# A change to a kernel

A Trainium2 kernel in Tile for eight cores. Each change is traced through the code before it is run; then its result is given, and at the end why.

## The kernel

This version passes the check below. Lines that stand in the diff are not repeated here, as marked.

~~~python
# ... lines 1 to 16 stand in the diff
    out = outs[0]
    from contextlib import ExitStack
    es = ExitStack()
    with es:
        cst = es.enter_context(tc.sbuf_pool(name="cst", bufs=1))
        wk = es.enter_context(tc.sbuf_pool(name="wk", bufs=2))
        sm = es.enter_context(tc.sbuf_pool(name="sm", bufs=4))
# ... lines 24 to 40 stand in the diff
            wn[n] = w
# ... lines 42 to 63 stand in the diff
            SP.dma_start(out=gk[:, :, k, :], in_=ins[f"L0_xattn_{n}_kernel"][:, :].rearrange("(c p) h -> p c h", p=128))
# ... lines 65 to 131 stand in the diff
        wT = {}
        def w_trans(n, e):
            w = cst.tile([128, 2, 256], BF, name="t" + n)
            transpose4([wn[n][:, ob, ib * 128:(ib + 1) * 128] for ib in range(2) for ob in range(2)], w[:], e)
# ... lines 136 to 155 stand in the diff
                t = b * 2 + q
# ... lines 157 to 172 stand in the diff
                    t = g * 2 + q
                    for ib in range(2):
                        c0 = q * 256 + ib * 128
# ... lines 176 to 288 stand in the diff
            for sb in range(2):
                reg = gp[:, sb * 8:(sb + 1) * 8]
                s0 = c0 + sb * 128
                for c in range(6):
                    src = cT if c < 4 else x1T
                    T.matmul(reg, lhsT=src[:, c % 2, s0:s0 + 128], rhs=gk[:, (c + 2) % 6, :, :].rearrange("p a h -> p (a h)"),
                             start=(c == 0), stop=False)
                T.matmul(reg, lhsT=ones[:, :128], rhs=gbr[:], start=False, stop=True)
# ... lines 297 to 302 stand in the diff
            S.activation(ee[:], af[:], AF.Exp, scale=-1.0)
            ll = sm.tile([128, 2, 4], F32, name="ll", tag="ll")
# ... lines 305 to 316 stand in the diff
            M = sm.tile([4, 256], BF, name="M", tag="M")
# ... lines 318 to 396 stand in the diff
            m1 = sm.tile([128, 1], F32, name="fm1", tag="fm1")
            V.tensor_scalar(m1[:], mx[:], 1e-5, 1.0 / 127.0, op0=OP.max, op1=OP.mult)
            sc = sm.tile([128, 1], F32, name="fsc", tag="fsc")
            V.reciprocal(sc[:], m1[:])
# ... lines 401 to 414 stand in the diff
                for k, n in enumerate(("w_gate", "w_up")):
# ... lines 416 to 426 stand in the diff
            V.tensor_scalar(m2[:], mu[:], kp[:], 1e-5, op0=OP.mult, op1=OP.max)
            m3 = sm.tile([128, 1], F32, name="m3", tag="m3")
            V.tensor_scalar(m3[:], m2[:], 1.0 / 127.0, None, op0=OP.mult)
            r3 = sm.tile([128, 1], F32, name="r3", tag="r3")
# ... lines 431 to 470 stand in the diff
~~~

## The check

Each version is built for the chip and then run in the instruction-level simulator with its race detector on. The run must end, and the outputs must be finite and agree with the reference within bounds. A version can fail by a data race, a semaphore race, a deadlock, NaN or inf, wrong values, a read of memory that it has not written, or a refusal by the build. The simulator fills memory that was never written with NaN and refuses most reads of bytes that still belong to an earlier tile. Tile gives a tile its slot at its first write; tiles of one tag take their slots in the order in which the code first writes them, while other ready work may be reordered; a deadlock over slots is found when the kernel is built.

## Change 1, to the kernel above

~~~diff
--- before.py
+++ after.py
@@ -1,16 +1,39 @@
 from concourse import bass, mybir
-from concourse.masks import make_identity
 AF = mybir.ActivationFunctionType
 OP = mybir.AluOpType
 AX = mybir.AxisListType
 BF = mybir.dt.bfloat16
 F16 = mybir.dt.float16
 F32 = mybir.dt.float32
+U16 = mybir.dt.uint16
 CORES = ("core_a", "core_b", "hbm")
 MAGIC = 1536.0
-SHIFT = 40.0
+SHIFT = 50.0
 def input_shard_spec():
     return {"x": (CORES, None, None), "ctx_1024": (CORES, None, None)}
+def chain(*gens):
+    for g in gens:
+        yield from g
+def weave(*lanes):
+    lanes = [list(l) for l in lanes]
+    while lanes:
+        for l in list(lanes):
+            for _ in range(l[1]):
+                try:
+                    next(l[0])
+                except StopIteration:
+                    lanes.remove(l)
+                    break
+def lead(main, *others):
+    others = [list(o) for o in others]
+    for _ in main:
+        for o in list(others):
+            for _ in range(o[1]):
+                try:
+                    next(o[0])
+                except StopIteration:
+                    others.remove(o)
+                    break
 def kernel(tc, ins, outs):
     nc = tc.nc
     V, S, G, T, SP = nc.vector, nc.scalar, nc.gpsimd, nc.tensor, nc.sync
@@ -24,17 +47,18 @@
         ps = es.enter_context(tc.psum_pool(name="ps", bufs=2))
         def big():
             return ps.tile([128, 1024], F32, tag="big", name="big")
-        def acc():
-            return ps.tile([128, 512], F32, tag="acc", name="acc")
+        def acc(dt=F32):
+            return ps.tile([128, 512 if dt == F32 else 1024], dt, tag="acc", name="acc", bufs=3)
         def obank():
-            return ps.tile([128, 512], F32, tag="ob", name="ob")
-        def trt(dt=BF):
-            return ps.tile([128, 1024], dt, tag="acc", name="tr")
-        S.preload_act_table_set("natural_log_exp_and_others")
+            return ps.tile([128, 512], F32, tag="ob", name="ob", bufs=1)
+        yo = cst.tile([128, 4, 256], BF, name="yo")
+        every = [cst.tile([128, 8, 256], BF, name=f"every{t}") for t in range(4)]
+        cc = es.enter_context(tc.collective(replica_groups=[list(range(8))], shared_outs=[e[:] for e in every], sems=4))
+        es.enter_context(tc.manual_schedule(engines={V.engine, S.engine, T.engine, G.engine}))
         xt = cst.tile([128, 4, 256], BF, name="xt")
         SP.dma_start(out=xt[:], in_=ins["x"][:, :, :].rearrange("b (t p) d -> p (b t) d", p=128))
         wn = {}
-        row = {}
+        wrow = {}
         def load_w(n, e):
             w = cst.tile([128, 2, 256], BF, name="n" + n)
             e.dma_start(out=w[:], in_=ins["L0_attn_" + n][:, :].rearrange("(o p) i -> p o i", p=128))
@@ -42,22 +66,35 @@
         def load_row(n, e):
             r = cst.tile([1, 256], BF, name="r" + n)
             e.dma_start(out=r[:], in_=ins["L0_attn_" + n][:].rearrange("(o d) -> o d", o=1))
-            row[n] = r
+            wrow[n] = r
         load_w("Wq", S)
         load_w("Wk", SP)
-        load_row("bq", G)
-        load_row("bk", G)
+        bqk = cst.tile([4, 128], BF, name="bqk")
+        S.dma_start(out=bqk[0:2, :], in_=ins["L0_attn_bq"][:].rearrange("(o d) -> o d", o=2))
+        SP.dma_start(out=bqk[2:4, :], in_=ins["L0_attn_bk"][:].rearrange("(o d) -> o d", o=2))
+        S.preload_act_table_set("natural_log_exp_and_others")
         load_w("Wv", S)
-        load_row("bv", G)
         hank = cst.tile([128, 16, 384], BF, name="hank")
         pb = ins["L0_attn_pos_bias"][:, :]
-        for g in range(4):
+        def load_hank(g):
             src = bass.AP(pb.tensor, pb.offset + g * 4 * 1023, [[1, 128], [1023, 4], [1, 384]])
             SP.dma_start(out=hank[:, g * 4:(g + 1) * 4, :], in_=src)
-        load_w("Wo", SP)
-        load_row("bo", G)
+        load_row("bv", SP)
+        load_hank(0)
+        load_hank(1)
+        load_hank(2)
         cx = cst.tile([128, 4, 256], BF, name="cx")
         SP.dma_start(out=cx[:], in_=ins["ctx_1024"][:, :, :].rearrange("b (t p) d -> p (b t) d", p=128))
+        load_hank(3)
+        fwn = {}
+        def load_ffn(n):
+            shp = [128, 8, 256] if n != "w_down" else [128, 2, 1024]
+            w = cst.tile(shp, BF, name="n" + n)
+            SP.dma_start(out=w[:], in_=ins["L0_ffn_" + n][:, :].rearrange("(o p) i -> p o i", p=128))
+            fwn[n] = w
+        load_ffn("w_gate")
+        load_w("Wo", SP)
+        load_row("bo", SP)
         gk = cst.tile([128, 6, 2, 4], BF, name="gk")
         gbr = cst.tile([1, 8], BF, name="gbr")
         for k, n in enumerate(("igate", "fgate")):
@@ -65,67 +102,65 @@
             SP.dma_start(out=gbr[:, k * 4:(k + 1) * 4], in_=ins[f"L0_xattn_{n}_bias"][:].rearrange("(o h) -> o h", o=1))
         osr = cst.tile([1, 256], BF, name="osr")
         SP.dma_start(out=osr[:], in_=ins["L0_xattn_outnorm_scale"][:].rearrange("(o d) -> o d", o=1))
-        fwn = {}
-        for n in ("w_gate", "w_up"):
-            w = cst.tile([128, 8, 256], BF, name="n" + n)
-            SP.dma_start(out=w[:], in_=ins["L0_ffn_" + n][:, :].rearrange("(o p) i -> p o i", p=128))
-            fwn[n] = w
-        w = cst.tile([128, 2, 1024], BF, name="nw_down")
-        SP.dma_start(out=w[:], in_=ins["L0_ffn_w_down"][:, :].rearrange("(o p) i -> p o i", p=128))
-        fwn["w_down"] = w
-        def band(t, n, op, fill, base, pat, cm, init=0.0):
+        load_ffn("w_up")
+        load_ffn("w_down")
+        def band(t, op, fill, base, pat, cm, init=0.0):
             G.memset(t, init)
             G.affine_select(out=t, in_=t, compare_op=op, fill=fill, base=base, pattern=pat, channel_multiplier=cm)
         ident = cst.tile([128, 128], BF, name="ident")
-        band(ident[:], 128, OP.not_equal, 1.0, 0, [[-1, 128]], 1)
-        ones = cst.tile([1, 512], BF, name="ones")
-        V.memset(ones[:], 1.0)
+        band(ident[:], OP.not_equal, 1.0, 0, [[-1, 128]], 1)
         anti = cst.tile([128, 128], BF, name="anti")
-        band(anti[:], 128, OP.not_equal, 1.0, -127, [[1, 128]], 1)
-        hmask = cst.tile([128, 2, 1], F32, name="hmask")
+        band(anti[:], OP.not_equal, 1.0, -127, [[1, 128]], 1)
+        hmask = cst.tile([128, 2], F32, name="hmask")
         idv = ident[:, :].rearrange("p (a e c) -> p a e c", e=2, c=16)
         for e in range(2):
-            V.tensor_reduce(hmask[:, e, :], idv[:, :, e, :], axis=AX.XY, op=OP.add)
+            V.tensor_reduce(hmask[:, e:e + 1], idv[:, :, e, :], axis=AX.XY, op=OP.add)
         shift = cst.tile([128, 1], F32, name="shift")
         V.memset(shift[:], -SHIFT)
         magic = cst.tile([128, 1], F32, name="magic")
         V.memset(magic[:], MAGIC)
+        mmagic = cst.tile([128, 1], F32, name="mmagic")
+        V.memset(mmagic[:], -MAGIC)
+        ones = cst.tile([1, 128], BF, name="ones")
+        V.memset(ones[:], 1.0)
         Va = cst.tile([128, 4, 16, 17], BF, name="Va")
         V.memset(Va[:], 1.0)
         Ca = cst.tile([128, 4, 4, 65], BF, name="Ca")
-        V.memset(Ca[:], 1.0)
         mhalf = cst.tile([128, 8], F32, name="mhalf")
-        V.memset(mhalf[:], -0.5)
         onesf = cst.tile([128, 128], F32, name="onesf")
-        V.memset(onesf[:], 1.0)
         onesb = cst.tile([128, 1], BF, name="onesb")
-        V.memset(onesb[:], 1.0)
         identh = cst.tile([128, 128], F16, name="identh")
-        G.tensor_copy(identh[:], ident[:])
         identf = cst.tile([128, 128], F32, name="identf")
-        G.tensor_copy(identf[:], ident[:])
         cmask = cst.tile([128, 128], BF, name="cmask")
-        band(cmask[:], 128, OP.is_ge, 1e30, 0, [[1, 128]], -1)
         triu = cst.tile([128, 128], F32, name="triu")
-        band(triu[:], 128, OP.is_ge, 0.0, 0, [[1, 128]], -1, init=1.0)
         selp = cst.tile([4, 4, 128], BF, name="selp")
-        band(selp[:], 128, OP.not_equal, 1.0, 0, [[-1, 4], [0, 128]], 1)
         cen = cst.tile([128, 128], BF, name="cen")
-        V.memset(cen[:], 0.0)
-        for k in range(2):
-            V.memset(cen[k * 64:(k + 1) * 64, k * 64:(k + 1) * 64], -1.0 / 64)
-        V.tensor_tensor(cen[:], cen[:], ident[:], op=OP.add)
+        def late_consts():
+            G.memset(Ca[:], 1.0)
+            G.memset(mhalf[:], -0.5)
+            G.memset(onesf[:], 1.0)
+            G.memset(onesb[:], 1.0)
+            G.tensor_copy(identh[:], ident[:])
+            G.tensor_copy(identf[:], ident[:])
+            band(cmask[:], OP.is_ge, 1e30, 0, [[1, 128]], -1)
+            band(triu[:], OP.is_ge, 0.0, 0, [[1, 128]], -1, init=1.0)
+            band(selp[:], OP.not_equal, 1.0, 0, [[-1, 4], [0, 128]], 1)
+            G.memset(cen[:], 0.0)
+            for k in range(2):
+                G.memset(cen[k * 64:(k + 1) * 64, k * 64:(k + 1) * 64], -1.0 / 64)
+            G.tensor_tensor(cen[:], cen[:], ident[:], op=OP.add)
         def evac(dst, src, eng):
             if eng is S:
                 S.copy(dst, src)
             else:
                 eng.tensor_copy(dst, src)
         def transpose4(src_blocks, dst, eng):
-            t = trt()
+            t = acc(BF)
             n = len(src_blocks)
             for i, sblk in enumerate(src_blocks):
                 T.transpose(t[:, i * 128:(i + 1) * 128], sblk, ident[:])
             evac(dst, t[:, :n * 128].rearrange("p (a b) -> p a b", b=dst.shape[-1]), eng)
+        late_consts()
         xT = cst.tile([128, 2, 512], BF, name="xT")
         for ib in range(2):
             transpose4([xt[:, t, ib * 128:(ib + 1) * 128] for t in range(4)], xT[:, ib:ib + 1, :], V if ib else S)
@@ -136,20 +171,27 @@
             wT[n] = w
         w_trans("Wq", V)
         w_trans("Wk", S)
+        bt = acc(BF)
+        T.transpose(bt[:, 0:4], bqk[:, :], ident[:4, :4])
+        bcol = cst.tile([128, 4], F32, name="bcol")
+        V.tensor_copy(bcol[:], bt[:, 0:4])
+        bq4 = cst.tile([128, 2], F32, name="bq4")
+        V.tensor_scalar(bq4[:], bcol[:, 0:2], 0.25, None, op0=OP.mult)
+        bk1 = cst.tile([128, 2], F32, name="bk1")
+        V.tensor_scalar(bk1[:], bcol[:, 2:4], hmask[:, 1:2], None, op0=OP.mult)
         QT = cst.tile([128, 2, 512], BF, name="QT")
         KT = cst.tile([128, 2, 2, 512], BF, name="KT")
-        def qk_proj(db):
+        def q_proj(db):
             a = acc()
             for ib in range(2):
-                T.matmul(a[:], lhsT=wT["Wq"][:, ib, db * 128:(db + 1) * 128], rhs=xT[:, ib, :], start=(ib == 0), stop=False)
-            T.matmul(a[:], lhsT=row["bq"][:, db * 128:(db + 1) * 128], rhs=ones[:], start=False, stop=True)
-            S.activation(QT[:, db, :], a[:], AF.Copy, scale=0.25)
+                T.matmul(a[:], lhsT=wT["Wq"][:, ib, db * 128:(db + 1) * 128], rhs=xT[:, ib, :], start=(ib == 0), stop=(ib == 1))
+            S.activation(QT[:, db, :], a[:], AF.Identity, scale=0.25, bias=bq4[:, db:db + 1])
+        def k_proj(db):
             a = acc()
             for ib in range(2):
-                T.matmul(a[:], lhsT=wT["Wk"][:, ib, db * 128:(db + 1) * 128], rhs=xT[:, ib, :], start=(ib == 0), stop=False)
-            T.matmul(a[:], lhsT=row["bk"][:, db * 128:(db + 1) * 128], rhs=ones[:], start=False, stop=True)
-            V.tensor_scalar(KT[:, 0, db, :], a[:], hmask[:, 0, :], None, op0=OP.mult)
-            V.tensor_scalar(KT[:, 1, db, :], a[:], hmask[:, 1, :], None, op0=OP.mult)
+                T.matmul(a[:], lhsT=wT["Wk"][:, ib, db * 128:(db + 1) * 128], rhs=xT[:, ib, :], start=(ib == 0), stop=(ib == 1))
+            V.tensor_scalar(KT[:, 0, db, :], a[:], bcol[:, 2 + db:3 + db], hmask[:, 0:1], op0=OP.add, op1=OP.mult)
+            S.activation(KT[:, 1, db, :], a[:], AF.Identity, scale=hmask[:, 1:2], bias=bk1[:, db:db + 1])
         def v_proj(b):
             a = acc()
             for q in range(2):
@@ -157,16 +199,16 @@
                 reg = a[:, q * 256:(q + 1) * 256]
                 for ib in range(2):
                     T.matmul(reg, lhsT=xT[:, ib, t * 128:(t + 1) * 128], rhs=wT["Wv"][:, ib, :], start=(ib == 0), stop=False)
-                T.matmul(reg, lhsT=ones[:, :128], rhs=row["bv"][:], start=False, stop=True)
+                T.matmul(reg, lhsT=ones[:, :128], rhs=wrow["bv"][:], start=False, stop=True)
             V.tensor_copy(Va[:, b * 2:b * 2 + 2, :, 0:16], a[:].rearrange("p (t h d) -> p t h d", d=16, t=2))
-        qk_proj(0)
-        w_trans("Wv", V)
-        v_proj(0)
+        q_proj(0)
+        k_proj(0)
         cT = cst.tile([128, 2, 512], BF, name="cT")
         osb = cst.tile([128, 256], F32, name="osb")
         def ctx_setup():
             for ib in range(2):
                 transpose4([cx[:, t, ib * 128:(ib + 1) * 128] for t in range(4)], cT[:, ib:ib + 1, :], V)
+                yield
             for g in range(2):
                 a = acc()
                 for q in range(2):
@@ -176,113 +218,161 @@
                         T.matmul(a[:, c0:c0 + 128], lhsT=cT[:, ib, t * 128:(t + 1) * 128], rhs=cen[:], start=True, stop=True,
                                  skip_group_check=True)
                 V.tensor_copy(Ca[:, g * 2:g * 2 + 2, :, 0:64], a[:].rearrange("p (t h d) -> p t h d", d=64, t=2))
+                yield
             a = acc()
             T.matmul(a[:, :256], lhsT=ones[:, :128], rhs=osr[:], start=True, stop=True)
             V.tensor_copy(osb[:], a[:, :256])
+            yield
         wqT = {}
         wmean = {}
-        def ffn_weights():
-            for n in ("w_gate", "w_up", "w_down"):
-                wf = fwn[n]
-                flat = wf[:, :, :].rearrange("p a b -> p (a b)")
-                ab = wk.tile([128, 2048], BF, name="ab", tag="ab", bufs=1)
-                V.tensor_scalar(ab[:].bitcast(mybir.dt.uint16), flat.bitcast(mybir.dt.uint16), 0x7FFF, None, op0=OP.bitwise_and)
-                a = acc()
-                for c in range(16):
-                    T.matmul(a[:, 0:1], lhsT=ab[:, c * 128:(c + 1) * 128], rhs=onesb[:, 0:1], start=(c == 0), stop=(c == 15))
-                cs = sm.tile([128, 1], F32, name="wcs")
-                V.tensor_copy(cs[:], a[:, 0:1])
-                T.matmul(a[:, 4:5], lhsT=onesf[:], rhs=cs[:], start=True, stop=True)
-                m = cst.tile([128, 1], F32, name="m" + n)
-                V.tensor_scalar(m[:], a[:, 4:5], 1.0 / 262144.0, 1e-5, op0=OP.mult, op1=OP.max)
-                sc = cst.tile([128, 1], F32, name="s" + n)
-                V.reciprocal(sc[:], m[:])
-                r16 = wk.tile([128, 2048], F16, name="r16", tag="r16", bufs=1)
-                G.tensor_scalar(r16[:], flat, sc[:], MAGIC, op0=OP.mult, op1=OP.add)
-                r17 = wk.tile([128, 2048], F16, name="r17", tag="r17", bufs=1)
-                G.tensor_scalar(r17[:], r16[:], MAGIC + 1, MAGIC - 1, op0=OP.min, op1=OP.max)
-                nb = 2 if n != "w_down" else 8
-                wt = cst.tile([128, nb, 2048 // nb], BF, name="q" + n)
-                wtf = wt[:, :, :].rearrange("p a b -> p (a b)")
-                for g in range(2):
-                    t = trt(F16)
-                    for j in range(8):
-                        if n != "w_down":
-                            c0 = j * 256 + g * 128
-                        else:
-                            ib, ob = divmod(g * 8 + j, 2)
-                            c0 = ob * 1024 + ib * 128
-                        T.transpose(t[:, j * 128:(j + 1) * 128], r17[:, c0:c0 + 128], identh[:])
-                    V.tensor_scalar(wtf[:, g * 1024:(g + 1) * 1024], t[:], -MAGIC, None, op0=OP.add)
-                wqT[n] = wt
-                wmean[n] = m
+        r17s = {}
+        def ffn_scale(n):
+            flat = fwn[n][:, :, :].rearrange("p a b -> p (a b)")
+            ab = wk.tile([128, 2048], BF, name="ab", tag="ab", bufs=1)
+            V.tensor_scalar(ab[:].bitcast(U16), flat.bitcast(U16), 0x7FFF, None, op0=OP.bitwise_and)
+            yield
+            a = acc()
+            for c in range(16):
+                T.matmul(a[:, 0:1], lhsT=ab[:, c * 128:(c + 1) * 128], rhs=onesb[:, 0:1], start=(c == 0), stop=(c == 15))
+            cs = sm.tile([128, 1], F32, name="wcs")
+            V.tensor_copy(cs[:], a[:, 0:1])
+            yield
+            a = acc()
+            T.matmul(a[:, 4:5], lhsT=onesf[:], rhs=cs[:], start=True, stop=True)
+            m = cst.tile([128, 1], F32, name="m" + n)
+            V.tensor_scalar(m[:], a[:, 4:5], 1.0 / 262144.0, 1e-5, op0=OP.mult, op1=OP.max)
+            sc = cst.tile([128, 1], F32, name="s" + n)
+            V.reciprocal(sc[:], m[:])
+            wmean[n] = m
+            yield
+            r17 = cst.tile([128, 2048], F16, name="q16" + n)
+            for q in range(4):
+                c = slice(q * 512, (q + 1) * 512)
+                r16 = wk.tile([128, 512], F16, name="r16", tag="r16")
+                G.tensor_scalar(r16[:], flat[:, c], sc[:], MAGIC, op0=OP.mult, op1=OP.add)
+                G.tensor_scalar(r17[:, c], r16[:], MAGIC - 1, MAGIC + 1, op0=OP.max, op1=OP.min)
+                yield
+            r17s[n] = r17
+        def ffn_trans(n, e):
+            r17 = r17s[n]
+            nb = 2 if n != "w_down" else 8
+            wt = cst.tile([128, nb, 2048 // nb], BF, name="q" + n)
+            wtf = wt[:, :, :].rearrange("p a b -> p (a b)")
+            for g in range(2):
+                t = acc(F16)
+                for j in range(8):
+                    if n != "w_down":
+                        c0 = j * 256 + g * 128
+                    else:
+                        ib, ob = divmod(g * 8 + j, 2)
+                        c0 = ob * 1024 + ib * 128
+                    T.transpose(t[:, j * 128:(j + 1) * 128], r17[:, c0:c0 + 128], identh[:])
+                dst = wtf[:, g * 1024:(g + 1) * 1024]
+                if e[g] is S:
+                    S.activation(dst, t[:], AF.Identity, bias=mmagic[:])
+                else:
+                    V.tensor_scalar(dst, t[:], -MAGIC, None, op0=OP.add)
+                yield
+            wqT[n] = wt
         def rstd(var, eps, n):
             ve = sm.tile([128, n], F32, name="ve", tag=f"ve{n}")
             V.tensor_scalar(ve[:], var, eps, None, op0=OP.add)
             rs = sm.tile([128, n], F32, name="rs", tag=f"rs{n}")
             G.tensor_tensor(rs[:], ve[:], mhalf[:, :n], op=OP.pow)
             return rs
-        def layernorm(dst, src):
+        def layernorm(dst, src, e):
             st = sm.tile([128, 6], F32, name="st", tag="st")
             V.bn_stats(st[:], src)
             mv = sm.tile([128, 2], F32, name="mv", tag="mv")
             V.bn_aggr(mv[:], st[:])
             rs = rstd(mv[:, 1:2], 1e-5, 1)
-            V.tensor_scalar(dst, src, mv[:, 0:1], rs[:], op0=OP.subtract, op1=OP.mult)
+            yield
+            if e is S:
+                nb = sm.tile([128, 1], F32, name="nb", tag="nb")
+                V.scalar_tensor_tensor(nb[:], mv[:, 0:1], -1.0, rs[:], op0=OP.mult, op1=OP.mult)
+                S.activation(dst, src, AF.Identity, scale=rs[:], bias=nb[:])
+            else:
+                V.tensor_scalar(dst, src, mv[:, 0:1], rs[:], op0=OP.subtract, op1=OP.mult)
         x1 = cst.tile([128, 4, 256], BF, name="x1")
         x1T = cst.tile([128, 2, 512], BF, name="x1T")
         x2 = cst.tile([128, 4, 256], F32, name="x2")
-        yo = cst.tile([128, 4, 256], BF, name="yo")
-        def attn_core(b, hooks={}):
-            Op = [obank(), obank()]
-            for hp in range(8):
+        lall = cst.tile([128, 4, 16], F32, name="lall")
+        oTs = {}
+        PAIRS = [(hb + a, hb + a + 2) for hb in (0, 8) for a in (0, 1, 4, 5)]
+        def attn(b):
+            Os = {}
+            pend = []
+            def scores(i):
                 s = big()
-                for k in range(2):
-                    h = hp * 2 + k
-                    reg = s[:, k * 512:(k + 1) * 512]
+                for k, h in enumerate(PAIRS[i]):
                     for kb in range(2):
                         c0 = 128 - 128 * kb
-                        T.matmul(reg[:, kb * 256:(kb + 1) * 256], lhsT=anti[:], rhs=hank[:, h, c0:c0 + 256],
+                        T.matmul(s[:, k * 512 + kb * 256:k * 512 + kb * 256 + 256], lhsT=anti[:], rhs=hank[:, h, c0:c0 + 256],
                                  start=(kb == 0), stop=False, skip_group_check=True)
-                for k in range(2):
-                    h = hp * 2 + k
-                    reg = s[:, k * 512:(k + 1) * 512]
-                    db, st, e = h // 8, (h % 8) // 2, h % 2
-                    for kb in range(2):
+                for kb in range(2):
+                    for k, h in enumerate(PAIRS[i]):
+                        db, st, e = h // 8, (h % 8) // 2, h % 2
                         k0 = b * 256 + kb * 128
-                        T.matmul(reg[:, kb * 256:(kb + 1) * 256], lhsT=KT[st * 32:(st + 1) * 32, e, db, k0:k0 + 128],
+                        T.matmul(s[:, k * 512 + kb * 256:k * 512 + kb * 256 + 256],
+                                 lhsT=KT[st * 32:(st + 1) * 32, e, db, k0:k0 + 128],
                                  rhs=QT[st * 32:(st + 1) * 32, db, b * 256:(b + 1) * 256],
                                  start=False, stop=(kb == 1), skip_group_check=True)
                 P = wk.tile([128, 1024], BF, name="P", tag="P", bufs=4)
                 S.activation(P[:], s[:], AF.Exp, bias=shift[:])
-                for k in range(2):
-                    h = hp * 2 + k
+                pend.append((i, P))
+            def pv():
+                i, P = pend.pop(0)
+                half = i // 4
+                if i % 4 == 0:
+                    Os[half] = obank()
+                for k, h in enumerate(PAIRS[i]):
                     for qt in range(2):
+                        o0 = (qt * 8 + h % 8) * 17
                         for kb in range(2):
-                            T.matmul(Op[qt][:, h * 17:(h + 1) * 17],
-                                     lhsT=P[:, k * 512 + kb * 256 + qt * 128:k * 512 + kb * 256 + qt * 128 + 128],
-                                     rhs=Va[:, b * 2 + kb, h, :], start=(kb == 0), stop=(kb == 1), skip_group_check=True)
-                if hp in hooks:
-                    hooks[hp]()
-            return Op
-        def attn_post(b, Op):
+                            p0 = k * 512 + kb * 256 + qt * 128
+                            T.matmul(Os[half][:, o0:o0 + 17], lhsT=P[:, p0:p0 + 128], rhs=Va[:, b * 2 + kb, h, :],
+                                     start=(kb == 0), stop=(kb == 1), skip_group_check=True)
+                if i % 4 == 3:
+                    ov = Os[half][:, :272].rearrange("p (h d) -> p h d", d=17)
+                    V.tensor_copy(lall[:, b * 2 + half, :], ov[:, :, 16])
+                    rc = sm.tile([128, 16, 1], F32, name="rc", tag="rc")
+                    V.reciprocal(rc[:], ov[:, :, 16:17])
+                    on = wk.tile([128, 2, 128], BF, name="on", tag="on", bufs=4)
+                    V.tensor_tensor(on[:].rearrange("p q (h d) -> p (q h) d", d=16), ov[:, :, 0:16],
+                                    rc[:].to_broadcast([128, 16, 16]), op=OP.mult)
+                    ons[b, half] = on
+            scores(0)
+            yield
+            for i in range(1, 8):
+                scores(i)
+                yield
+                pv()
+                yield
+            pv()
+            yield
+        ons = {}
+        def post(b, e):
+            oT = wk.tile([128, 2, 256], BF, name="oT", tag="oT")
+            for half in range(2):
+                transpose4([ons[b, half][:, qt, :] for qt in range(2)], oT[:, half:half + 1, :], V)
+                yield
+            aa = {}
             for qt in range(2):
                 t = b * 2 + qt
-                ov = Op[qt][:, :272].rearrange("p (h d) -> p h d", d=17)
-                rc = sm.tile([128, 16, 1], F32, name="rc", tag="rc")
-                V.reciprocal(rc[:], ov[:, :, 16:17])
-                on = wk.tile([128, 256], BF, name="on", tag="on")
-                V.tensor_tensor(on[:].rearrange("p (h d) -> p h d", d=16), ov[:, :, 0:16],
-                                rc[:].to_broadcast([128, 16, 16]), op=OP.mult)
-                oT = wk.tile([128, 2, 128], BF, name="oT", tag="oT")
-                transpose4([on[:, 0:128], on[:, 128:256]], oT[:], V)
                 a = acc()
                 for ib in range(2):
-                    T.matmul(a[:, :256], lhsT=oT[:, ib, :], rhs=wT["Wo"][:, ib, :], start=(ib == 0), stop=False)
+                    T.matmul(a[:, :256], lhsT=oT[:, ib, qt * 128:(qt + 1) * 128], rhs=wT["Wo"][:, ib, :], start=(ib == 0), stop=False)
                 T.matmul(a[:, :256], lhsT=ident[:], rhs=xt[:, t, :], start=False, stop=False)
-                T.matmul(a[:, :256], lhsT=ones[:, :128], rhs=row["bo"][:], start=False, stop=True)
-                layernorm(x1[:, t, :], a[:, :256])
+                T.matmul(a[:, :256], lhsT=ones[:, :128], rhs=wrow["bo"][:], start=False, stop=True)
+                aa[qt] = layernorm(x1[:, t, :], a[:, :256], e)
+                next(aa[qt])
+                yield
+            for qt in range(2):
+                t = b * 2 + qt
+                for _ in aa[qt]:
+                    pass
                 transpose4([x1[:, t, ib * 128:(ib + 1) * 128] for ib in range(2)], x1T[:, :, t * 128:(t + 1) * 128], V)
+                yield
         def xattn(b):
             c0 = b * 256
             gp = acc()
@@ -297,6 +387,7 @@
             g = sm.tile([128, 2, 2, 4], F32, name="g", tag="g")
             V.tensor_copy(g[:].rearrange("p a b c -> p (a b c)"), gp[:, :16])
             fg = g[:, :, 1, :]
+            yield
             af = sm.tile([128, 2, 4], F32, name="af", tag="af")
             S.activation(af[:], fg, AF.Abs)
             ee = sm.tile([128, 2, 4], F32, name="ee", tag="ee")
@@ -305,12 +396,17 @@
             S.activation(ll[:], ee[:], AF.Ln, bias=1.0)
             lf = sm.tile([128, 2, 4], F32, name="lf", tag="lf")
             V.scalar_tensor_tensor(lf[:], fg, 0.0, ll[:], op0=OP.min, op1=OP.subtract)
+            yield
+            gp = acc()
             T.matmul(gp[:, 16:20], lhsT=triu[:], rhs=lf[:, 0, :], start=True, stop=True, skip_group_check=True)
             T.matmul(gp[:, 20:24], lhsT=onesf[:], rhs=lf[:, 0, :], start=True, stop=False, skip_group_check=True)
             T.matmul(gp[:, 20:24], lhsT=triu[:], rhs=lf[:, 1, :], start=False, stop=True, skip_group_check=True)
             csp = gp[:, 16:24].rearrange("p (a h) -> p a h", h=4)
             col = sm.tile([128, 2, 4], F32, name="col", tag="col")
             V.scalar_tensor_tensor(col[:], csp, -1.0, g[:, :, 0, :], op0=OP.mult, op1=OP.add)
+            cs = sm.tile([128, 2, 4], F32, name="cs", tag="cs")
+            V.tensor_copy(cs[:], csp)
+            yield
             ar = acc()
             for sb in range(2):
                 T.transpose(ar[0:4, sb * 128:(sb + 1) * 128], col[:, sb, :], identf[:])
@@ -318,79 +414,93 @@
             neg = sm.tile([4, 256], F32, name="neg", tag="neg")
             V.tensor_copy(neg[:], ar[0:4, 0:256])
             V.tensor_tensor_scan(M[:], neg[:], neg[:], -3.0e38, op0=OP.max, op1=OP.bypass)
-            mt = trt()
+            yield
+            mt = acc(BF)
             for sb in range(2):
                 T.transpose(mt[:, sb * 4:sb * 4 + 4], M[:, sb * 128:(sb + 1) * 128], ident[:4, :4])
-            ms = sm.tile([128, 2, 4], F32, name="ms", tag="ms")
-            V.tensor_copy(ms[:], mt[:, 0:8].rearrange("p (a h) -> p a h", h=4))
             nn = sm.tile([128, 2, 4], F32, name="nn", tag="nn")
-            V.tensor_tensor(nn[:], csp, ms[:], op=OP.add)
+            V.tensor_tensor(nn[:], cs[:], mt[:, 0:8].rearrange("p (a h) -> p a h", h=4), op=OP.add)
             en = sm.tile([128, 2, 4], F32, name="en", tag="en")
             S.activation(en[:], nn[:], AF.Exp, scale=-1.0)
-            C = []
-            for tb in range(2):
+            yield
+            D = [wk.tile([128, 4, 256 - tb * 128], F32, name="D", tag=f"D{tb}") for tb in range(2)]
+            C = [wk.tile([128, 4, 256 - tb * 128], BF, name="Ct", tag=f"Ct{tb}") for tb in range(2)]
+            def dbank(tb, heads):
                 s0 = tb * 128
                 ns = 256 - s0
-                if tb == 0:
-                    db_, qb_ = big(), big()
-                    d, qk = db_[:], qb_[:]
-                else:
-                    db_ = big()
-                    d, qk = db_[:, 0:512], None
-                    qa_, qb_ = db_, None
-                dv = d.rearrange("p (h s) -> p h s", s=ns)
-                for h in range(4):
-                    T.matmul(dv[:, h, :], lhsT=selp[0:4, h, :], rhs=M[:, s0:256],
-                             start=(h % 2 == 0 if tb == 0 else h == 0), stop=False, skip_group_check=True)
-                for h in range(4):
-                    T.matmul(dv[:, h, 0:128], lhsT=ident[:], rhs=cmask[:], start=False, stop=True, skip_group_check=True)
-                D = wk.tile([128, 4, ns], F32, name="D", tag=f"D{tb}")
-                for h in range(4):
-                    S.activation(D[:, h, :], dv[:, h, :], AF.Exp, bias=col[:, tb, h:h + 1], scale=-1.0)
-                Ct = wk.tile([128, 4, ns], BF, name="Ct", tag=f"Ct{tb}")
-                for e in range(2):
-                    if tb == 0:
-                        qv = qk[:, e * 512:(e + 1) * 512].rearrange("p (h s) -> p h s", s=ns)
-                    else:
-                        qv = (db_[:, 512:1024] if e == 0 else obank()[:, 0:512])[:, 0:256].rearrange("p (h s) -> p h s", s=ns)
-                    for hh in range(2):
-                        h = hh * 2 + e
-                        T.matmul(qv[:, hh, :], lhsT=cT[e * 64:e * 64 + 64, hh, c0 + s0:c0 + s0 + 128],
-                                 rhs=x1T[e * 64:e * 64 + 64, hh, c0 + s0:c0 + 256], start=(hh == 0), stop=True, skip_group_check=True)
-                    V.scalar_tensor_tensor(Ct[:, e::2, :], qv, 0.125, D[:, e::2, :], op0=OP.mult, op1=OP.mult)
-                C.append(Ct)
+                dv = acc()[:, 0:len(heads) * ns].rearrange("p (h s) -> p h s", s=ns)
+                for i, h in enumerate(heads):
+                    T.matmul(dv[:, i, :], lhsT=selp[0:4, h, :], rhs=M[:, s0:256], start=(i == 0), stop=False, skip_group_check=True)
+                for i, h in enumerate(heads):
+                    T.matmul(dv[:, i, 0:128], lhsT=ident[:], rhs=cmask[:], start=False, stop=True, skip_group_check=True)
+                for i, h in enumerate(heads):
+                    S.activation(D[tb][:, h, :], dv[:, i, :], AF.Exp, bias=col[:, tb, h:h + 1], scale=-1.0)
+            def qkbank(tb, e):
+                s0 = tb * 128
+                ns = 256 - s0
+                qv = acc()[:, 0:2 * ns].rearrange("p (h s) -> p h s", s=ns)
+                for hh in range(2):
+                    T.matmul(qv[:, hh, :], lhsT=cT[e * 64:e * 64 + 64, hh, c0 + s0:c0 + s0 + 128],
+                             rhs=x1T[e * 64:e * 64 + 64, hh, c0 + s0:c0 + 256], start=(hh == 0), stop=True, skip_group_check=True)
+                V.scalar_tensor_tensor(C[tb][:, e::2, :], qv, 0.125, D[tb][:, e::2, :], op0=OP.mult, op1=OP.mult)
+            dbank(0, (0, 2))
+            yield
+            dbank(0, (1, 3))
+            yield
+            qkbank(0, 0)
+            yield
+            dbank(1, (0, 1, 2, 3))
+            yield
+            qkbank(0, 1)
+            yield
+            qkbank(1, 0)
+            qkbank(1, 1)
+            yield
+            hvs = []
             for sb in range(2):
-                t = b * 2 + sb
-                hp = obank()
+                hp = acc()
                 for h in range(4):
                     for tb in range(sb + 1):
                         T.matmul(hp[:, h * 65:(h + 1) * 65], lhsT=C[tb][:, h, (sb - tb) * 128:(sb - tb) * 128 + 128],
                                  rhs=Ca[:, b * 2 + tb, h, :], start=(tb == 0), stop=(tb == sb), skip_group_check=True)
-                hv = hp[:, :260].rearrange("p (h d) -> p h d", d=65)
-                n1 = sm.tile([128, 4, 1], F32, name="n1", tag="n1")
-                V.tensor_tensor(n1[:], hv[:, :, 64:65], en[:, sb, :].unsqueeze(2), op=OP.max)
-                ng = sm.tile([128, 4, 1], F32, name="ng", tag="ng")
-                V.scalar_tensor_tensor(ng[:], hv[:, :, 64:65], -1.0, n1[:], op0=OP.mult, op1=OP.max)
-                n2 = sm.tile([128, 4, 1], F32, name="n2", tag="n2")
-                V.tensor_scalar(n2[:], ng[:], 1e-6, 0.0031622776601683794, op0=OP.add, op1=OP.mult)
-                n3 = sm.tile([128, 4, 1], F32, name="n3", tag="n3")
-                V.tensor_tensor(n3[:], n2[:], n2[:], op=OP.mult)
-                sq = wk.tile([128, 4, 64], F32, name="sq", tag="sq")
-                S.activation(sq[:], hv[:, :, 0:64], AF.Square, scale=0.125)
-                vr = sm.tile([128, 4, 1], F32, name="vr", tag="vr")
-                V.tensor_reduce(vr[:], sq[:], axis=AX.X, op=OP.add)
-                ve = sm.tile([128, 4], F32, name="ve4", tag="ve4")
-                V.tensor_tensor(ve[:], vr[:, :, 0], n3[:, :, 0], op=OP.add)
-                rs = sm.tile([128, 4], F32, name="rs4", tag="rs4")
-                G.tensor_tensor(rs[:], ve[:], mhalf[:, :4], op=OP.pow)
-                hs = wk.tile([128, 256], F32, name="hs", tag="hs")
-                V.tensor_tensor(hs[:].rearrange("p (h d) -> p h d", d=64), hv[:, :, 0:64],
-                                rs[:].unsqueeze(2).to_broadcast([128, 4, 64]), op=OP.mult)
-                hs2 = wk.tile([128, 256], F32, name="hs2", tag="hs2")
-                G.tensor_tensor(hs2[:], hs[:], osb[:], op=OP.mult)
-                r2 = wk.tile([128, 256], F32, name="r2", tag="r2")
-                V.tensor_tensor(r2[:], hs2[:], x1[:, t, :], op=OP.add)
-                layernorm(x2[:, t, :], r2[:])
+                hvs.append(hp[:, :260].rearrange("p (h d) -> p h d", d=65))
+            lanes = [xtail(b, sb, hvs[sb], en) for sb in range(2)]
+            while lanes:
+                for l in list(lanes):
+                    try:
+                        next(l)
+                        yield
+                    except StopIteration:
+                        lanes.remove(l)
+        def xtail(b, sb, hv, en):
+            t = b * 2 + sb
+            sq = wk.tile([128, 4, 64], F32, name="sq", tag="sq")
+            S.activation(sq[:], hv[:, :, 0:64], AF.Square, scale=0.125)
+            n1 = sm.tile([128, 4, 1], F32, name="n1", tag="n1")
+            V.tensor_tensor(n1[:], hv[:, :, 64:65], en[:, sb, :].unsqueeze(2), op=OP.max)
+            ng = sm.tile([128, 4, 1], F32, name="ng", tag="ng")
+            V.scalar_tensor_tensor(ng[:], hv[:, :, 64:65], -1.0, n1[:], op0=OP.mult, op1=OP.max)
+            n2 = sm.tile([128, 4, 1], F32, name="n2", tag="n2")
+            V.tensor_scalar(n2[:], ng[:], 1e-6, 0.0031622776601683794, op0=OP.add, op1=OP.mult)
+            n3 = sm.tile([128, 4, 1], F32, name="n3", tag="n3")
+            V.tensor_tensor(n3[:], n2[:], n2[:], op=OP.mult)
+            yield
+            vr = sm.tile([128, 4, 1], F32, name="vr", tag="vr")
+            V.tensor_reduce(vr[:], sq[:], axis=AX.X, op=OP.add)
+            ve = sm.tile([128, 4], F32, name="ve4", tag="ve4")
+            V.tensor_tensor(ve[:], vr[:, :, 0], n3[:, :, 0], op=OP.add)
+            rs = sm.tile([128, 4], F32, name="rs4", tag="rs4")
+            G.tensor_tensor(rs[:], ve[:], mhalf[:, :4], op=OP.pow)
+            yield
+            hs = wk.tile([128, 256], F32, name="hs", tag="hs")
+            V.tensor_tensor(hs[:].rearrange("p (h d) -> p h d", d=64), hv[:, :, 0:64],
+                            rs[:].unsqueeze(2).to_broadcast([128, 4, 64]), op=OP.mult)
+            hs2 = wk.tile([128, 256], F32, name="hs2", tag="hs2")
+            G.tensor_tensor(hs2[:], hs[:], osb[:], op=OP.mult)
+            r2 = wk.tile([128, 256], F32, name="r2", tag="r2")
+            G.tensor_tensor(r2[:], hs2[:], x1[:, t, :], op=OP.add)
+            yield
+            yield from layernorm(x2[:, t, :], r2[:], S)
         def ffn(t):
             mx = sm.tile([128, 1], F32, name="fmx", tag="fmx")
             V.tensor_reduce(mx[:], x2[:, t, :], axis=AX.X, op=OP.max, apply_absolute_value=True)
@@ -401,14 +511,16 @@
             xq = wk.tile([128, 256], F16, name="xq", tag="xq")
             V.tensor_scalar(xq[:], x2[:, t, :], sc[:], MAGIC, op0=OP.mult, op1=OP.add)
             zs = sm.tile([128, 1], F32, name="zs", tag="zs")
-            G.tensor_scalar(zs[:], m1[:], wmean["w_gate"][:], 0.5, op0=OP.mult, op1=OP.mult)
+            V.tensor_scalar(zs[:], m1[:], wmean["w_gate"][:], None, op0=OP.mult)
             kp = sm.tile([128, 1], F32, name="kp", tag="kp")
-            G.tensor_scalar(kp[:], zs[:], m1[:], wmean["w_up"][:], op0=OP.mult, op1=OP.mult)
-            tt = trt(F16)
+            V.tensor_scalar(kp[:], m1[:], wmean["w_up"][:], None, op0=OP.mult)
+            yield
+            tt = acc(F16)
             for ib in range(2):
                 T.transpose(tt[:, ib * 128:(ib + 1) * 128], xq[:, ib * 128:(ib + 1) * 128], identh[:])
             xqT = wk.tile([128, 2, 128], BF, name="xqT", tag="xqT")
             V.tensor_scalar(xqT[:].rearrange("p a b -> p (a b)"), tt[:, :256], MAGIC + 127, -MAGIC, op0=OP.min, op1=OP.add)
+            yield
             u = wk.tile([128, 1024], F32, name="u", tag="u")
             for c in range(2):
                 gu = big()
@@ -416,11 +528,10 @@
                     for ib in range(2):
                         T.matmul(gu[:, k * 512:(k + 1) * 512], lhsT=xqT[:, ib, :], rhs=wqT[n][:, ib, c * 512:(c + 1) * 512],
                                  start=(ib == 0), stop=(ib == 1))
-                th = wk.tile([128, 512], F32, name="th", tag="th")
-                S.activation(th[:], gu[:, 0:512], AF.Tanh, scale=zs[:])
-                v1 = wk.tile([128, 512], F32, name="v1", tag="v1")
-                V.scalar_tensor_tensor(v1[:], th[:], 1.0, gu[:, 0:512], op0=OP.add, op1=OP.mult)
-                V.tensor_tensor(u[:, c * 512:(c + 1) * 512], v1[:], gu[:, 512:1024], op=OP.mult)
+                th = wk.tile([128, 512], F32, name="th", tag="th", bufs=4)
+                S.activation(th[:], gu[:, 0:512], AF.Silu, scale=zs[:])
+                yield
+                V.tensor_tensor(u[:, c * 512:(c + 1) * 512], th[:], gu[:, 512:1024], op=OP.mult)
             mu = sm.tile([128, 1], F32, name="mu", tag="mu")
             V.tensor_reduce(mu[:], u[:], axis=AX.X, op=OP.max, apply_absolute_value=True)
             m2 = sm.tile([128, 1], F32, name="m2", tag="m2")
@@ -431,40 +542,41 @@
             V.reciprocal(r3[:], m3[:])
             s2 = sm.tile([128, 1], F32, name="s2", tag="s2")
             V.tensor_tensor(s2[:], r3[:], kp[:], op=OP.mult)
+            sd = sm.tile([128, 1], F32, name="sd", tag="sd")
+            V.tensor_tensor(sd[:], m3[:], wmean["w_down"][:], op=OP.mult)
             hq = wk.tile([128, 1024], F16, name="hq", tag="hq")
-            S.activation(hq[:], u[:], AF.Identity, bias=magic[:], scale=s2[:])
-            tt = trt(F16)
-            for k in range(8):
-                T.transpose(tt[:, k * 128:(k + 1) * 128], hq[:, k * 128:(k + 1) * 128], identh[:])
+            for c in range(2):
+                S.activation(hq[:, c * 512:(c + 1) * 512], u[:, c * 512:(c + 1) * 512], AF.Identity, bias=magic[:], scale=s2[:])
+            yield
             hT = wk.tile([128, 1024], BF, name="hT", tag="hT")
-            V.tensor_scalar(hT[:], tt[:], MAGIC + 127, -MAGIC, op0=OP.min, op1=OP.add)
-            a = obank()
+            for c in range(2):
+                tt = acc(F16)
+                for k in range(4):
+                    kk = c * 4 + k
+                    T.transpose(tt[:, k * 128:(k + 1) * 128], hq[:, kk * 128:(kk + 1) * 128], identh[:])
+                V.tensor_scalar(hT[:, c * 512:(c + 1) * 512], tt[:, :512], MAGIC + 127, -MAGIC, op0=OP.min, op1=OP.add)
+            yield
+            a = acc()
             for k in range(8):
                 T.matmul(a[:, :256], lhsT=hT[:, k * 128:(k + 1) * 128], rhs=wqT["w_down"][:, k, :], start=(k == 0), stop=(k == 7))
-            sd = sm.tile([128, 1], F32, name="sd", tag="sd")
-            G.tensor_tensor(sd[:], m3[:], wmean["w_down"][:], op=OP.mult)
             r = wk.tile([128, 256], F32, name="r", tag="r")
             V.scalar_tensor_tensor(r[:], a[:, :256], sd[:], x2[:, t, :], op0=OP.mult, op1=OP.add)
-            layernorm(yo[:, t, :], r[:])
-        every = [cst.tile([128, 8, 256], BF, name=f"every{t}") for t in range(4)]
+            yield
+            yield from layernorm(yo[:, t, :], r[:], V)
+            yield
+            send(t)
         ov = out[:, :, :].rearrange("(r b) (q p) d -> p r b q d", r=8, p=128)
-        with tc.collective(replica_groups=[list(range(8))], shared_outs=[e[:] for e in every], sems=4) as cc:
-            def send(t):
-                n = cc.remote_dma_broadcast_einops(every[t][:], yo[:, t, :], remote_sem=cc.sems[t], repeat="R p f -> S p R f")
-                cc.wait_inc(cc.sems[t], n, acquire=[every[t][:]])
-                SP.dma_start(out=ov[:, :, t // 2, t % 2, :], in_=every[t][:])
-            def late():
-                qk_proj(1)
-                w_trans("Wo", V)
-                v_proj(1)
-            Op = attn_core(0, {0: late})
-            attn_post(0, Op)
-            ctx_setup()
-            xattn(0)
-            Op = attn_core(1)
-            attn_post(1, Op)
-            ffn_weights()
-            xattn(1)
-            for t in range(4):
-                ffn(t)
-                send(t)
+        def send(t):
+            n = cc.remote_dma_broadcast_einops(every[t][:], yo[:, t, :], remote_sem=cc.sems[t], repeat="R p f -> S p R f")
+            cc.wait_inc(cc.sems[t], n, acquire=[every[t][:]])
+            SP.dma_start(out=ov[:, :, t // 2, t % 2, :], in_=every[t][:])
+        def fn(f, *a):
+            f(*a)
+            yield
+        fill = chain(fn(w_trans, "Wv", V), fn(v_proj, 0), fn(q_proj, 1), fn(k_proj, 1), fn(v_proj, 1), ctx_setup(),
+                     fn(w_trans, "Wo", V), ffn_scale("w_gate"), ffn_scale("w_up"), ffn_scale("w_down"))
+        lead(attn(0), (fill, 1))
+        tr = chain(ffn_trans("w_gate", (S, V)), ffn_trans("w_up", (S, V)), ffn_trans("w_down", (S, V)))
+        weave((attn(1), 1), (chain(post(0, V), xattn(0)), 1), (chain(fill, tr), 1))
+        weave((chain(post(1, V), xattn(1)), 2), (chain(fn(lambda: None), fn(lambda: None), ffn(0)), 1), (chain(fn(lambda: None), fn(lambda: None), ffn(1)), 1))
+        weave((ffn(2), 1), (ffn(3), 1))
~~~

### Trace

**Step 1. Hunks in order.**
- Header: `U16`, `SHIFT` 40→50, generator helpers `chain`, `weave`, `lead`.
- Pools: `acc` gets three slots and a dtype, `ob` one, `big` two; `trt` goes. `yo`, `every` and the collective move to the top; `manual_schedule` covers V, S, T, G.
- Loads: `bqk` [4,128] replaces two bias rows; bias rows move from G to SP; DMA order changes.
- Constants: `hmask` becomes [128,2], `mmagic` is new, `ones` shrinks to [1,128], late constants move to G.
- Projections: bias through `bcol`, `bq4`, `bk1`.
- FFN weights: `ffn_scale`, `ffn_trans`, `q16*` tiles.
- Layernorm gains a yield and an S path.
- Attention: head pairs (h, h+2), one `ob` bank per half, `ons`, `oT` [128,2,256].
- xattn: every PSUM tile from `acc`; `xtail` lanes.
- ffn: Silu, new `kp`, `sd`, split transposes.
- Tail: `lead` and three `weave` calls.

**Step 2. PSUM space.** `big` is 4 KiB × 2 = 4 banks, `acc` 2 KiB × 3 = 3 banks (1024 two-byte elements are also 2 KiB), `ob` 1 bank. The sum is 8 banks, all that a partition has according to the Trainium skill's PSUM page. It fits exactly.

**Step 3. SBUF.** `cst` is near 110 KiB (`hank` 12, `every` 16, `fwn` 12, `q*` 12, `q16*` 12, the rest small) and `wk` near 65 KiB. With about 10 KiB for `sm`, this still lies under 208 KiB.

**Step 4. Names and first writers.** `row` becomes `wrow` in its surviving users, bv and bo. `ones[:]` with 512 columns was used only by the removed bias matmuls; remaining uses are `ones[:, :128]`. `ons`, `ov` and `send` are bound before any generator runs, and `ov` inside `pv` is local. `late_consts()` runs before every reader of `identh`, `Ca`, `mhalf`, `cen`. Every name has a writer ahead of its reader.

**Step 5. Bias loads.** Could leaving G lose a cast? The passing code loads weights, `osr` and `gbr` into BF tiles on SP, which cannot cast. The input dtypes of bq, bk, bv and bo are not printed; one dtype for all parameters is likely but remains a small residue.

**Step 6. Projections.** The transpose of `bqk[4,128]` gives [128,4]: columns 0–1 are bq blocks, 2–3 bk blocks. QT = 0.25a + `bq4`, with `bq4` = 0.25·bq. KT[0] = (a+bk)·hmask0; KT[1] = a·hmask1 + `bk1`, with `bk1` = bk·hmask1. These equal the old values. V and S both read `a`, and Tile serialises two engines on one bank.

**Step 7. Is Va ready for `pv`?** `lead`: scores(0), Wv transpose; scores(1), `v_proj(0)`; then `pv` for i=0 reads Va[0..1]. Next come `q_proj(1)`, scores(2), `k_proj(1)`. Heads ≥ 8 first appear at i=4. `attn` yields 16 times, so fill step 11 (Wo) and steps 6–10 (context) precede `post(0)`. Order closes in the printed chain.

**Step 8. Scores.** Pair (0,2) uses row tiles st=0 and st=1, which may run together. Unordered, these two row tiles must not share a bank, but k=0 writes columns 0–511 and k=1 512–1023: separate banks. Within a bank the row tile of the KT matmuls is constant. The kb=0 `anti` matmul clears the bits, kb=1 overwrites, then KT adds. The pairs cover 0,2,1,3,4,6,5,7 and the same plus 8.

**Step 9. PV.** `o0` runs to (15·17)+17 = 272 columns in one bank. Each group is kb=0 then kb=1 with nothing between, so a later `start` destroys no open sum. `on` holds (qt, h%8, d), `oT[:, half]` holds 128 model dims by 256 tokens, matching `wT["Wo"][:, ib]`. At i=3 V reads the bank; at i=4 the single `ob` slot is taken again after those reads in program order.

**Step 10. Can `acc` deadlock with three slots?** Fixed engine order makes this the central question: a tile's first write must not wait for a reader that is held up behind that write. Most steps allocate and read inside one step. Tiles held over a yield are `aa[0]`, `aa[1]` in `post`, and the two `hp` tiles in `xattn`; both pairs are in the same lane and never coexist. The other lanes (`ffn_scale`, `ffn_trans`, `ffn`) use one live tile per step; `hT`'s second `tt` follows V's read of the first. When `aa[0]` ends, its transpose makes two live. The maximum is 2 + 1 = 3, given that slots come from a free pool.

**Step 11. `big` in ffn.** `gu` stays live over a yield. ffn(0) and ffn(1) hold one each; before its second `gu` each lane issues the `tensor_tensor` that frees the first. In the third weave no attention runs. Two slots suffice. `u`, `hq`, `hT`, `r` have two slots for two lanes; `mv` and `rs1` have four, against two from `post` plus two from ffn.

**Step 12. xattn.** `dbank(0,(0,2))` precedes `qkbank(0,0)`, `dbank(0,(1,3))` precedes `qkbank(0,1)`, `dbank(1,...)` precedes both `qkbank(1,*)`. Strided heads e::2 match. The second `gp` is read by `col` and `cs` at once; `nn` then uses `cs` and one PSUM operand, as VectorE allows. `hp` uses 260 columns with consecutive groups. `hs2` and `r2` on G touch SBUF only.

**Step 13. FFN algebra.** Old: zs = half of m1·wg, u = (tanh+1)·g·up, factor zs·m1·wu. New: silu(m1·wg·g)·up with factor m1·wu. These are the same product. Silu is in the function list of the Trainium skill's ScalarE page; interleaving with Exp costs table loads only. Clamp order max/min is equivalent, and `mmagic` removes 1536 on S.

**Step 14. SHIFT and send.** exp(s−50) stays normal in fp32 unless a whole row lies below about −37. The draw is not printed, but such scores are unlikely. Each t has its own semaphore; `send(1)` precedes `send(0)` identically on every core. The collective encloses all work and closes before the pools, though its internals are not printed.

**Step 15. Weighing.** No step ends in a failure. The riskiest access is the `acc` write in the fill lane while `post` or `xattn` holds two tiles; `bufs=3` with one short-lived tile per other lane closes it. Residual doubt sits with the bias dtypes, the collective's queue use and the builder's fixed ordering. The version is forecast to pass.

Verdict before the run: it passes the check (chance of passing: 77 in 100).

### Result

The version passed the check.

## Why change 1 passed

A near version deadlocked:

~~~text
concourse.bass_interp.DeadlockException: Deadlock detected!
Tile big_1206 (needed by I-1207, InstMatmult from kernel.py::529) is waiting for a slot of tag 'big' (without tag= or offset=, a tile's tag is its name) of pool 'ps' (bufs=2); all of that tag's slots are held by big_1173, big_1181.
If the tiles on a line above must be live at the same time, raise bufs= for their tag or give some of them another tag.
Core 0, ins I-1208, InstMatmult from kernel.py::529 deadlocked waiting for instruction I-1207, InstMatmult from kernel.py::529 to start in instruction I-1208
[cut]
~~~

From that version to this one:

~~~diff
--- before.py
+++ after.py
@@ -238,4 +238,5 @@
             V.tensor_copy(cs[:], a[:, 0:1])
             yield
+            a = acc()
             T.matmul(a[:, 4:5], lhsT=onesf[:], rhs=cs[:], start=True, stop=True)
             m = cst.tile([128, 1], F32, name="m" + n)
@@ -522,5 +523,4 @@
             yield
             u = wk.tile([128, 1024], F32, name="u", tag="u")
-            gus = []
             for c in range(2):
                 gu = big()
@@ -531,10 +531,6 @@
                 th = wk.tile([128, 512], F32, name="th", tag="th", bufs=4)
                 S.activation(th[:], gu[:, 0:512], AF.Silu, scale=zs[:])
-                gus.append((gu, th))
-                yield
-            for c in range(2):
-                gu, th = gus[c]
+                yield
                 V.tensor_tensor(u[:, c * 512:(c + 1) * 512], th[:], gu[:, 512:1024], op=OP.mult)
-            yield
             mu = sm.tile([128, 1], F32, name="mu", tag="mu")
             V.tensor_reduce(mu[:], u[:], axis=AX.X, op=OP.max, apply_absolute_value=True)
~~~

The likeliest break is tag `big`: two slots, and the second `weave` runs `ffn(0)` and `ffn(1)` side by side, each lane keeping its `gu` across a `yield`. By then `attn(1)` has ended and xattn takes only `acc()`, so two live tiles fit exactly. After the yield each lane issues `V.tensor_tensor(u[:, c * 512:(c + 1) * 512], th[:], gu[:, 512:1024], op=OP.mult)`. That is the last read of its tile, and it stands before the next `gu = big()`.

The near version put `gus.append((gu, th))` there and moved the multiplies into a second loop. In the written order each lane then takes both its tiles before the multiplies that free either: four for two slots. The message fits: `big_1206` waits while `big_1173` and `big_1181` hold every slot. These are likely `ffn(0)`'s second tile and the two lanes' first ones; the message does not name the lanes. I-1208 only waits behind I-1207.

The rule comes from the code and the message: under `manual_schedule`, a tile's first write must not need a slot whose last read is held up behind that write.

The added `a = acc()` in `ffn_scale` bears on another tag. Without it that lane holds one `acc` tile over a yield; a count gives three beside `aa[0]` and `aa[1]`, which still fits.

On a chip. No chip run of this version is shown, and a pass in the simulator leaves that open.

The trace in hindsight. Step 11 decided it: "before its second `gu` each lane issues the `tensor_tensor` that frees the first" is the line that matters, and the message bears it out. Step 10's `acc` count of three also recounts.

Two false steps and a misplaced one. Step 3, "`wk` near 65 KiB": the printed tiles sum to about 72 KiB, which still leaves room with `cst`. Step 14, "`send(1)` precedes `send(0)`": both lanes have equal step counts and `ffn(0)` is resumed first in each round, so `send(0)` comes first. Step 11, "In the third weave no attention runs", looks at the wrong call: `ffn(0)` and `ffn(1)` stand in the second `weave`, beside `post(1)` and `xattn(1)`; no `attn` runs there either, so its count of `big` holds.

Step 5's bias dtypes and step 14's score range and collective internals rested on what is not printed; the pass settles them for this test. Step 10's free pool of slots was assumed.

To carry over. When generator lanes that share a pool tag are interleaved under a fixed issue order, add up over all lanes the tiles held across each yield. Each tile's last read must come before the first write that would exceed `bufs`, or at least not be held up behind it.
